# A change to a kernel

A Trainium2 kernel in Tile for eight cores. Each change is traced through the code before it is run; then its result is given, and at the end why.

## The inputs

From the reference program:

~~~python
kernel_name = 'mk_seq_preln_d2_jaxref_r8_dfd815'
~~~

The reference program's inputs, by name, type and shape, before any split over the cores:

~~~text
L0_attn_x: bfloat16 [1, 2048, 128]
L0_attn_Wq: bfloat16 [16, 128]
L0_attn_bq: bfloat16 [16]
L0_attn_Wk: bfloat16 [16, 128]
L0_attn_bk: bfloat16 [16]
L0_attn_Wv: bfloat16 [128, 128]
L0_attn_bv: bfloat16 [128]
L0_attn_gamma: bfloat16 [1]
L0_ffn_gate_w: bfloat16 [128, 64]
L0_ffn_gate_bias: bfloat16 [64]
L0_ffn_all_gate_proj: bfloat16 [64, 128, 96]
L0_ffn_all_up_proj: bfloat16 [64, 128, 96]
L0_ffn_all_down_proj: bfloat16 [64, 96, 128]
L0_ffn_sh_gate: bfloat16 [128, 192]
L0_ffn_sh_up: bfloat16 [128, 192]
L0_ffn_sh_down: bfloat16 [192, 128]
L1_attn_W_off: bfloat16 [128, 64]
L1_attn_b_off: bfloat16 [64]
L1_attn_W_attn: bfloat16 [128, 32]
L1_attn_b_attn: bfloat16 [32]
L1_attn_W_out: bfloat16 [128, 128]
L1_attn_b_out: bfloat16 [128]
L1_ffn_gate_w: bfloat16 [8, 128]
L1_ffn_gate_up_proj: bfloat16 [8, 1024, 128]
L1_ffn_down_proj: bfloat16 [8, 128, 512]
~~~

## The kernel

This version passes the check below.

~~~python
import concourse.bass as bass
from concourse import mybir
F32 = mybir.dt.float32
F32R = mybir.dt.float32r
BF16 = mybir.dt.bfloat16
FP16 = mybir.dt.float16
I32 = mybir.dt.int32
AF = mybir.ActivationFunctionType
ALU = mybir.AluOpType
AX = mybir.AxisListType
ET = mybir.EngineType
EPS = 1e-5
def input_shard_spec():
    return {}
def kernel(tc, ins, outs):
    nc = tc.nc
    out = outs[0]
    V, S, T, G = nc.vector, nc.scalar, nc.tensor, nc.gpsimd
    x = ins["L0_attn_x"]
    with (
        tc.sbuf_pool(name="const", bufs=1) as cp,
        tc.sbuf_pool(name="work", bufs=2) as wp,
        tc.sbuf_pool(name="small", bufs=2) as sp,
        tc.psum_pool(name="ps", bufs=1) as pp,
        tc.manual_schedule(engines={ET.PE, ET.Activation, ET.DVE, ET.Pool, ET.SP}),
    ):
        def big(shape=None):
            return pp.tile(shape or [128, 2, 512], F32, tag="big", bufs=3, name="big")
        def sm(shape, dt=F32):
            return pp.tile(shape, dt, tag="sm", bufs=2, name="sm")
        S.preload_act_table_set("natural_log_exp_and_others")
        pid = S.partition_id()
        xT = cp.tile([128, 1, 2048], BF16, name="xT")
        nc.sync.dma_start_transpose(xT[:], x[0, :, :])
        xo = cp.tile([128, 2, 128], BF16, name="xo")
        S.dma_start(out=xo[:], in_=x[0, bass.ds(pid * 256, 256), :].rearrange("(a p) d -> p a d", p=128))
        wqk = cp.tile([16, 2, 128], BF16, name="wqk")
        nc.sync.dma_start(out=wqk[:, 1, :], in_=ins["L0_attn_Wk"][:, :])
        nc.sync.dma_start(out=wqk[:, 0, :], in_=ins["L0_attn_Wq"][:, :])
        bqk = cp.tile([16, 2], BF16, name="bqk")
        nc.sync.dma_start(out=bqk[:, 1:2], in_=ins["L0_attn_bk"][:].unsqueeze(1))
        nc.sync.dma_start(out=bqk[:, 0:1], in_=ins["L0_attn_bq"][:].unsqueeze(1))
        wv = cp.tile([128, 128], BF16, name="wv")
        S.dma_start(out=wv[:], in_=ins["L0_attn_Wv"][:, :])
        oneb = cp.tile([128, 128], BF16, name="oneb")
        V.memset(oneb[:], 1.0)
        def warm(n):
            pw = sm([128, 128])
            for _ in range(n):
                T.matmul(pw[:], oneb[:], oneb[:], start=True, stop=True)
        warm(33)
        ones32 = cp.tile([128, 128], F32, name="ones32")
        G.memset(ones32[:], 1.0)
        id32 = cp.tile([128, 128], F32, name="id32")
        G.affine_select(id32[:], ones32[:], [[-1, 128]], ALU.is_equal, 0.0, base=0, channel_multiplier=1)
        wT = cp.tile([128, 2, 4, 32], BF16, name="wT")
        G.memset(wT[:], 0.0)
        rep = cp.tile([16, 4, 32], BF16, name="rep")
        G.memset(rep[:], 0.0)
        neg4 = cp.tile([128, 128], BF16, name="neg4")
        G.memset(neg4[:], 0.0)
        kz = cp.tile([128, 4, 512], BF16, name="kz")
        G.memset(kz[:], 0.0)
        Va = cp.tile([128, 16, 8, 17], BF16, name="Va")
        G.memset(Va[:, :, :, 16:17], 1.0)
        bvb = cp.tile([128, 128], BF16, name="bvb")
        G.dma_start(out=bvb[:], in_=ins["L0_attn_bv"][:].partition_broadcast(128))
        gam = cp.tile([128, 1], BF16, name="gam")
        G.dma_start(out=gam[:], in_=ins["L0_attn_gamma"][:].partition_broadcast(128))
        gwb = cp.tile([128, 64], BF16, name="gwb")
        G.dma_start(out=gwb[:], in_=ins["L0_ffn_gate_w"][:, :])
        gbb = cp.tile([128, 64], BF16, name="gbb")
        G.dma_start(out=gbb[:], in_=ins["L0_ffn_gate_bias"][:].partition_broadcast(128))
        gam32 = cp.tile([128, 1], F32, name="gam32")
        gw32 = cp.tile([128, 64], F32, name="gw32")
        gbb2 = cp.tile([128, 64], F32, name="gbb2")
        onec = cp.tile([128, 128], BF16, name="onec")
        V.memset(onec[:], 1.0 / 128)
        epst = cp.tile([128, 1], F32, name="epst")
        V.memset(epst[:], EPS)
        cmat = cp.tile([128, 128], BF16, name="cmat")
        V.tensor_scalar(cmat[:], id32[:], -1.0 / 128, None, ALU.add)
        idb = cp.tile([128, 128], BF16, name="idb")
        V.tensor_copy(idb[:], id32[:])
        V.tensor_copy(rep[:, :, 0:16], id32[0:16, 0:16].unsqueeze(1).broadcast_to([16, 4, 16]))
        idh = cp.tile([128, 128], FP16, name="idh")
        V.tensor_scalar(idh[:], id32[:], 4.0, None, ALU.mult)
        hmask = cp.tile([128, 8], F32, name="hmask")
        V.tensor_reduce(hmask[:], id32[:].rearrange("p (c a b) -> p a c b", c=4, b=2)[:, 0:8], AX.XY, ALU.add)
        hmB = cp.tile([128, 8, 128], BF16, name="hmB")
        V.tensor_copy(hmB[:], hmask[:].unsqueeze(2).broadcast_to([128, 8, 128]))
        V.memset(neg4[0:1, :], -4.0)
        sc = 0.2 / 2 ** 0.5
        wqkc = cp.tile([16, 2, 128], BF16, name="wqkc")
        ws = sp.tile([16, 2], F32, name="ws")
        V.tensor_reduce(ws[:], wqk[:], AX.X, ALU.add)
        V.tensor_scalar(ws[:], ws[:], 1.0 / 128, None, ALU.mult)
        V.tensor_scalar(wqkc[:, 1, :], wqk[:, 1, :], ws[:, 1:2], None, ALU.subtract)
        V.tensor_scalar(wqkc[:, 0, :], wqk[:, 0, :], ws[:, 0:1], sc, ALU.subtract, ALU.mult)
        wvc = cp.tile([128, 128], BF16, name="wvc")
        wvT = cp.tile([128, 128], BF16, name="wvT")
        wvs = sp.tile([128, 1], F32, name="wvs")
        sq = wp.tile([128, 2048], BF16, name="sq", tag="A", bufs=1)
        sqo = cp.tile([128, 256], BF16, name="sqo")
        xoT = cp.tile([128, 256], BF16, name="xoT")
        xcs = [sm([128, 512]), sm([128, 512]), big(), big()]
        for c in range(4):
            xc = xcs[c][:] if c < 2 else xcs[c][:, 0, :]
            T.matmul(xc, cmat[:], xT[:, 0, c * 512:(c + 1) * 512], start=True, stop=True)
            S.activation(sq[:, c * 512:(c + 1) * 512], xc, AF.Square)
        pt = pp.tile([128, 256], BF16, tag="sm", bufs=2, name="pto")
        for hf in range(2):
            T.transpose(pt[:, hf * 128:(hf + 1) * 128], xo[:, hf, :], idb[:])
        V.tensor_copy(xoT[:], pt[:])
        V.tensor_reduce(wvs[:], wv[:], AX.X, ALU.add)
        V.tensor_scalar(wvs[:], wvs[:], 1.0 / 128, None, ALU.mult)
        V.tensor_scalar(wvc[:], wv[:], wvs[:], None, ALU.subtract)
        bo = sm([128, 512])
        T.matmul(bo[:, 0:256], cmat[:], xoT[:], start=True, stop=True)
        S.activation(sqo[:], bo[:, 0:256], AF.Square)
        kvv = big()
        T.matmul(kvv[:, 1, 0:2], rep[:].rearrange("p a b -> p (a b)"), bqk[:], start=True, stop=True)
        for c in range(4):
            T.matmul(kvv[32 * c:32 * c + 32, 0, :], onec[:, 0:32], sq[:, c * 512:(c + 1) * 512], start=True, stop=True, tile_position=(0, 32 * c))
        lnk = wp.tile([128, 512], F32, name="lnk", tag="hid", bufs=4)
        S.activation(lnk[:], kvv[:, 0, :], AF.Ln, bias=epst[:])
        S.activation(lnk[:], lnk[:], AF.Exp, scale=-0.5)
        pt = sm([128, 2, 16], BF16)
        T.transpose(pt[:, 0, :], wqkc[:, 0, :], idb[0:16, 0:16])
        T.transpose(pt[:, 1, :], wqkc[:, 1, :], idb[0:16, 0:16])
        V.tensor_copy(wT[:, :, :, 0:16], pt[:].unsqueeze(2).broadcast_to([128, 2, 4, 16]))
        bqk32 = cp.tile([128, 2], F32, name="bqk32")
        V.tensor_scalar(bqk32[:, 0:1], kvv[:, 1, 0:1], sc, None, ALU.mult)
        V.tensor_copy(bqk32[:, 1:2], kvv[:, 1, 1:2])
        ptv = pp.tile([128, 128], BF16, tag="sm", bufs=2, name="ptv")
        T.transpose(ptv[:], wvc[:], idb[:])
        V.tensor_copy(wvT[:], ptv[:])
        kv = sm([128, 512])
        for c in range(4):
            T.matmul(kv[32 * c:32 * c + 32, :], wT[:, 1, 0, :], xT[:, 0, c * 512:(c + 1) * 512], start=True, stop=True, tile_position=(0, 32 * c))
        bo2 = big()
        T.matmul(bo2[:, 0, 0:256], onec[:], sqo[:], start=True, stop=True)
        T.matmul(bo2[:, 0, 256:512], wT[:, 0].rearrange("p a b -> p (a b)"), xoT[:], start=True, stop=True)
        lno = wp.tile([128, 256], F32, name="lno", tag="hid", bufs=4)
        S.activation(lno[:], bo2[:, 0, 0:256], AF.Ln, bias=epst[:])
        S.activation(lno[:], lno[:], AF.Exp, scale=-0.5)
        pv = sm([128, 16])
        for j in range(16):
            T.matmul(pv[:, j:j + 1], sq[:, j * 128:(j + 1) * 128], onec[:, 0:1], start=(j == 0), stop=(j == 15), skip_group_check=True)
        rc = cp.tile([128, 16], F32, name="rc")
        S.activation(rc[:], pv[:, 0:16], AF.Ln, bias=epst[:])
        S.activation(rc[:], rc[:], AF.Exp, scale=-0.5)
        kf = wp.tile([128, 512], F32, name="kf", tag="hid", bufs=4)
        V.tensor_tensor(kf[:], kv[:], lnk[:], ALU.mult)
        def kzw(c, act):
            rs = slice(32 * c, 32 * c + 16)
            if act:
                S.activation(kz[rs, c, :], kf[rs, :], AF.Identity, bias=bqk32[rs, 1:2])
            else:
                V.tensor_scalar(kz[rs, c, :], kf[rs, :], bqk32[rs, 1:2], None, ALU.add)
        kab = sp.tile([128, 1], F32, name="kab")
        V.tensor_reduce(kab[:], kf[:], AX.X, ALU.max, apply_absolute_value=True)
        bka = sp.tile([16, 1], F32, name="bka")
        V.scalar_tensor_tensor(bka[:], bqk32[0:16, 1:2], -1.0, bqk32[0:16, 1:2], ALU.mult, ALU.max)
        kzw(0, False)
        kzw(1, True)
        for c in (2, 3):
            G.tensor_scalar(kz[32 * c:32 * c + 16, c, :], kf[32 * c:32 * c + 16, :], bqk32[32 * c:32 * c + 16, 1:2], None, ALU.add)
        pk = sm([1, 128])
        T.transpose(pk[:], kab[:], id32[:])
        qf = wp.tile([128, 256], F32, name="qf", tag="hid", bufs=4)
        V.tensor_tensor(qf[:], bo2[:, 0, 256:512], lno[:], ALU.mult)
        qT = cp.tile([128, 256], BF16, name="qT")
        V.tensor_scalar(qT[:], qf[:], bqk32[:, 0:1], None, ALU.add)
        qz = cp.tile([128, 8, 256], BF16, name="qz")
        def q_blocks(hf):
            ms = slice(hf * 128, (hf + 1) * 128)
            V.tensor_tensor(qz[:, :, ms], hmB[:], qT[:, ms].unsqueeze(1).broadcast_to([128, 8, 128]), ALU.mult)
        kr = sp.tile([1, 32], F32, name="kr")
        V.tensor_reduce(kr[:], pk[:].rearrange("p (c r) -> p r c", c=4), AX.X, ALU.max)
        q_blocks(0)
        pk2 = sm([16, 1])
        T.matmul(pk2[:], kr[:, 0:16], ones32[0:1, 0:1], start=True, stop=True)
        warm(10)
        Cq = cp.tile([128, 8, 256], BF16, name="Cq")
        PATH_A = {0, 1}
        tiles = [(hf, nt) for hf in range(2) for nt in range(16)]
        st_ = {}
        def score(i):
            hf, nt = tiles[i]
            s = big()
            st_[i] = [s, None, None]
            c, j = divmod(nt, 4)
            for b in range(2):
                T.matmul(s[:, b, :], kz[:, c, j * 128:(j + 1) * 128], qz[:, 4 * b:4 * b + 4, hf * 128:(hf + 1) * 128], start=True, stop=True)
        def relu(i):
            hf, nt = tiles[i]
            s = st_[i][0]
            r = wp.tile([128, 2, 512], FP16, name="relu", tag="t2k", bufs=3)
            st_[i][1] = r
            if i in PATH_A:
                S.activation(r[:], s[:], AF.Relu)
            else:
                V.scalar_tensor_tensor(r[:].rearrange("p a (h m) -> p (a h) m", m=128), s[:].rearrange("p a (h m) -> p (a h) m", m=128), 0.0, Cq[:, :, hf * 128:(hf + 1) * 128], ALU.max, ALU.subtract)
        for i in range(3):
            score(i)
        relu(0)
        relu(1)
        kmx = sp.tile([16, 1], F32, name="kmx")
        V.tensor_scalar(kmx[:], pk2[:], bka[:], 1.25 * 1.02, ALU.add, ALU.mult)
        hk = cp.tile([16, 8, 128], BF16, name="hk")
        V.tensor_scalar(hk[:], hmB[0:16], kmx[:], None, ALU.mult)
        qa = cp.tile([16, 256], BF16, name="qa")
        V.scalar_tensor_tensor(qa[:], qT[0:16], -1.0, qT[0:16], ALU.mult, ALU.max)
        def shift(hf):
            ms = slice(hf * 128, (hf + 1) * 128)
            for k in range(2):
                yield "P"
                b = sm([128, 4, 128])
                for h in range(4):
                    T.matmul(b[:, h, :], hk[:, 4 * k + h, :], qa[:, ms], start=(h == 0), stop=(h == 3), skip_group_check=True)
                if hf == 0:
                    yield "V"
                    V.tensor_scalar(Cq[:, 4 * k:4 * k + 4, ms], b[:], -18.75, 13.0, ALU.add, ALU.max)
                else:
                    yield "A"
                    S.activation(Cq[:, 4 * k:4 * k + 4, ms], b[:], AF.Copy)
                    G.tensor_scalar(Cq[:, 4 * k:4 * k + 4, ms], Cq[:, 4 * k:4 * k + 4, ms], -18.75, 13.0, ALU.add, ALU.max)
        def q_second():
            yield "V"
            G.tensor_tensor(qz[:, :, 128:256], hmB[:], qT[:, 128:256].unsqueeze(1).broadcast_to([128, 8, 128]), ALU.mult)
        for _ in shift(0):
            pass
        warm(14)
        relu(2)
        def values(c):
            vr = sm([128, 4, 8, 16])
            for j in range(4):
                n = c * 4 + j
                T.matmul(vr[:, j].rearrange("p a b -> p (a b)"), xT[:, 0, n * 128:(n + 1) * 128], wvT[:], start=(j == 0), stop=(j == 3), skip_group_check=True)
            for j in range(4):
                n = c * 4 + j
                S.activation(Va[:, n, :, 0:16], vr[:, j], AF.Copy, scale=rc[:, n:n + 1])
        Wg = cp.tile([128, 6144], BF16, name="Wg")
        Wu = cp.tile([128, 6144], BF16, name="Wu")
        Wd = cp.tile([128, 48, 128], BF16, name="Wd")
        shg = cp.tile([128, 192], BF16, name="shg")
        shu = cp.tile([128, 192], BF16, name="shu")
        shd = cp.tile([96, 2, 128], BF16, name="shd")
        def weight_loads():
            q = nc.sync
            q.dma_start(out=shg[:], in_=ins["L0_ffn_sh_gate"][:, :])
            q.dma_start(out=shu[:], in_=ins["L0_ffn_sh_up"][:, :])
            q.dma_start(out=shd[:], in_=ins["L0_ffn_sh_down"][:, :].rearrange("(a p) d -> p a d", a=2))
            q.dma_start(out=Wg[:].rearrange("p (e h) -> p e h", h=96), in_=ins["L0_ffn_all_gate_proj"][:, :, :].rearrange("e d h -> d e h"))
            q.dma_start(out=Wu[:].rearrange("p (e h) -> p e h", h=96), in_=ins["L0_ffn_all_up_proj"][:, :, :].rearrange("e d h -> d e h"))
            q.dma_start(out=Wd[:], in_=ins["L0_ffn_all_down_proj"][:, :, :].rearrange("e h d -> (e h) d").rearrange("(p c) d -> p c d", c=48))
        gup = cp.tile([128, 1, 8192], BF16, name="gup")
        dnT = cp.tile([128, 4, 1024], BF16, name="dnT")
        woff = cp.tile([128, 64], BF16, name="woff")
        wat = cp.tile([128, 32], BF16, name="wat")
        boff = cp.tile([128, 96], BF16, name="boff")
        wout = cp.tile([128, 128], BF16, name="wout")
        boutb = cp.tile([128, 128], BF16, name="boutb")
        gw1 = cp.tile([8, 128], BF16, name="gw1")
        wcat = cp.tile([128, 64], BF16, name="wcat")
        wcc = cp.tile([128, 64], F32, name="wcc")
        bcat = cp.tile([128, 64], F32, name="bcat")
        g1T = cp.tile([128, 8], F32, name="g1T")
        wsum = cp.tile([128, 128], F32, name="wsum")
        iota16 = cp.tile([128, 32, 16], BF16, name="iota16")
        iota8 = cp.tile([128, 32, 8], F32, name="iota8")
        m8c = cp.tile([128, 8], F32, name="m8c")
        blk = cp.tile([128, 8], F32, name="blk")
        sel = cp.tile([128, 8, 16], F32, name="sel")
        XB = cp.tile([128, 8, 8], F32, name="XB")
        def late_loads():
            q = nc.sync
            q.dma_start(out=woff[:], in_=ins["L1_attn_W_off"][:, :])
            q.dma_start(out=wat[:], in_=ins["L1_attn_W_attn"][:, :])
            q.dma_start(out=boff[:, 0:64], in_=ins["L1_attn_b_off"][:].partition_broadcast(128))
            q.dma_start(out=boff[:, 64:96], in_=ins["L1_attn_b_attn"][:].partition_broadcast(128))
            q.dma_start(out=wout[:], in_=ins["L1_attn_W_out"][:, :])
            q.dma_start(out=boutb[:], in_=ins["L1_attn_b_out"][:].partition_broadcast(128))
            q.dma_start(out=gw1[:], in_=ins["L1_ffn_gate_w"][:, :])
            q.dma_start_transpose(gup[:], ins["L1_ffn_gate_up_proj"][:, :, :].rearrange("e i d -> (e i) d"))
            q.dma_start_transpose(dnT[:], ins["L1_ffn_down_proj"][:, :, :].rearrange("e d i -> (e d) i"))
            G.tensor_copy(wcat[:, 0:32], woff[:].rearrange("p (a b) -> p a b", b=2)[:, :, 0])
            G.tensor_copy(wcat[:, 32:64], wat[:])
            G.tensor_copy(bcat[:, 0:32], boff[:, 0:64].rearrange("p (a b) -> p a b", b=2)[:, :, 0])
            G.tensor_copy(bcat[:, 32:64], boff[:, 64:96])
            def fold(dst, src, n):
                while n > 1:
                    n //= 2
                    o = dst if n == 1 else wp.tile(list(src.shape[:2]) + [n], F32, name=f"fold{src.shape[1]}_{n}", bufs=1)[:]
                    G.tensor_tensor(o, src[:, :, 0:n], src[:, :, n:2 * n], ALU.add)
                    src = o
            fold(m8c[:].unsqueeze(2), id32[:].rearrange("p (q b) -> p b q", b=8), 16)
            fold(blk[:].unsqueeze(2), id32[:].rearrange("p (j a) -> p j a", a=16), 16)
            fold(sel[:, 0, :].unsqueeze(2), id32[:].rearrange("p (a b) -> p a b", b=8), 8)
            G.tensor_copy(sel[:, 1:8, :], sel[:, 0:1, :].broadcast_to([128, 7, 16]))
            G.iota(iota16[:], [[0, 32], [1, 16]], base=0, channel_multiplier=0, allow_small_or_imprecise_dtypes=True)
            G.iota(iota8[:], [[0, 32], [1, 8]], base=0, channel_multiplier=0, allow_small_or_imprecise_dtypes=True)
        def late_consts():
            yield "P"
            p = sm([128, 192])
            T.matmul(p[:, 0:128], oneb[:], wout[:], start=True, stop=False, skip_group_check=True)
            T.matmul(p[:, 128:192], cmat[:], wcat[:], start=False, stop=True, skip_group_check=True)
            yield "V"
            V.tensor_copy(wsum[:], p[:, 0:128])
            V.tensor_copy(wcc[:], p[:, 128:192])
            yield "P"
            p2 = sm([128, 8], BF16)
            T.transpose(p2[:], gw1[:], idb[0:8, 0:8])
            yield "V"
            V.tensor_copy(g1T[:], p2[:])
        base = cp.tile([128, 2, 128], F32, name="base")
        mhalf = cp.tile([128, 1], F32, name="mhalf")
        G.memset(mhalf[:], -0.5)
        def residual():
            yield "V"
            G.tensor_copy(gam32[:], gam[:])
            G.tensor_copy(gw32[:], gwb[:])
            G.tensor_scalar(gbb2[:], gbb[:], 2.0, 1.0, ALU.mult, ALU.add)
            for hf in range(2):
                t = sp.tile([128, 128], F32, name="xnr")
                yield "V"
                mv, rs = stats(xo[:, hf, :])
                G.tensor_scalar(t[:], xo[:, hf, :], mv[:, 0:1], rs[:], ALU.subtract, ALU.mult)
                G.tensor_tensor(t[:], t[:], xo[:, hf, :], ALU.add)
                G.tensor_scalar(base[:, hf, :], bvb[:], gam32[:], 1.0, ALU.mult, ALU.mult)
                G.tensor_tensor(base[:, hf, :], base[:, hf, :], t[:], ALU.add)
        def stats(src):
            st = sp.tile([128, 6], F32, name="bst")
            V.bn_stats(st[:], src)
            mv = sp.tile([128, 2], F32, name="mv")
            V.bn_aggr(mv[:], st[:])
            rs = sp.tile([128, 1], F32, name="rs")
            G.tensor_scalar(rs[:], mv[:, 1:2], EPS, None, ALU.add)
            G.tensor_tensor(rs[:], rs[:], mhalf[:], ALU.pow)
            return mv, rs
        x1 = cp.tile([128, 2, 128], F32, name="x1")
        xn1T = [cp.tile([128, 128], FP16, name=f"xn1T{hf}") for hf in range(2)]
        Mx = cp.tile([128, 2, 128], F32, name="Mx")
        Oacc = {}
        cnt = cp.tile([128, 2], F32, name="cnt")
        def post(hf, expset):
            O = Oacc[hf]
            yield "V"
            rec = sp.tile([128, 8], F32, name="rec")
            V.tensor_scalar(rec[:], O[:, :, 16], 1e-30, None, ALU.max)
            V.reciprocal(rec[:], rec[:])
            V.tensor_scalar(rec[:], rec[:], gam32[:], None, ALU.mult)
            yield "V"
            t = sp.tile([128, 8, 16], F32, name="ot")
            V.tensor_tensor(t[:], O[:, :, 0:16], rec[:].unsqueeze(2).broadcast_to([128, 8, 16]), ALU.mult)
            good = sp.tile([128, 8], F32, name="good")
            V.tensor_scalar(good[:], O[:, :, 16], 1e-30, None, ALU.is_ge)
            yield "V"
            V.tensor_tensor(x1[:, hf, :], t[:].rearrange("p a b -> p (a b)"), base[:, hf, :], ALU.add)
            yield "V"
            mv, rs = stats(x1[:, hf, :])
            V.tensor_reduce(cnt[:, hf:hf + 1], good[:], AX.X, ALU.add)
            yield "W"
            yield "V"
            xn = sp.tile([128, 128], F32, name="xn")
            V.tensor_scalar(xn[:], x1[:, hf, :], mv[:, 0:1], rs[:], ALU.subtract, ALU.mult)
            yield "P"
            pt = sm([128, 128])
            T.transpose(pt[:], xn[:], id32[:])
            yield "V"
            t32 = sp.tile([128, 128], F32, name="t32")
            V.tensor_copy(t32[:], pt[:])
            G.tensor_copy(xn1T[hf][:], t32[:])
            yield "P"
            lg = sm([128, 64])
            T.matmul(lg[:], t32[:], gw32[:], start=True, stop=True)
            yield "A"
            sc_ = sp.tile([128, 64], F32, name="sgs")
            bi = sp.tile([128, 64], F32, name="sgb")
            if expset:
                S.activation(sc_[:], lg[:], AF.Exp, scale=-1.0)
                yield "V"
                V.tensor_scalar(sc_[:], sc_[:], 1.0, None, ALU.add)
                V.reciprocal(sc_[:], sc_[:])
                yield "V"
                V.tensor_tensor(bi[:], sc_[:], gbb[:], ALU.add)
            else:
                S.activation(sc_[:], lg[:], AF.Tanh, scale=0.5)
                yield "V"
                V.tensor_tensor(bi[:], sc_[:], gbb2[:], ALU.add)
                V.tensor_scalar(sc_[:], sc_[:], 1.0, None, ALU.add)
            yield "V"
            m8 = sp.tile([128, 8], F32, name="m8")
            V.max(m8[:], bi[:])
            yield "V"
            mk = sp.tile([128, 64], F32, name="mk")
            ssum = sp.tile([128, 1], F32, name="ssum")
            V.scalar_tensor_tensor(mk[:], bi[:], m8[:, 5:6], sc_[:], ALU.is_ge, ALU.mult, accum_out=ssum[:])
            yield "V"
            V.tensor_scalar(ssum[:], ssum[:], 1e-20 if expset else 2e-20, None, ALU.add)
            V.reciprocal(ssum[:], ssum[:])
            yield "V"
            mk2 = sp.tile([128, 64, 2], F32, name="mk2")
            V.tensor_scalar(mk2[:], mk[:].unsqueeze(2).broadcast_to([128, 64, 2]), ssum[:], 2.5, ALU.mult, ALU.mult)
            yield "P"
            pm = sm([128, 128])
            T.transpose(pm[:], mk2[:].rearrange("p a b -> p (a b)"), id32[:])
            yield "A"
            S.activation(Mx[:, hf, :], pm[:], AF.Copy)
        flag = cp.tile([1, 1], I32, name="flag")
        fval = []
        def make_flag():
            yield "P"
            p = sm([1, 1])
            for j in range(2):
                T.matmul(p[:], ones32[:, 0:1], cnt[:, j:j + 1], start=(j == 0), stop=(j == 1))
            yield "V"
            V.tensor_copy(flag[:], p[:])
            yield "W"
            yield "W"
            yield "W"
            fval.append(nc.values_load(flag[:], engines=[ET.PE, ET.Activation, ET.DVE, ET.Pool, ET.SP], min_val=0, max_val=2048))
        def ident(i):
            hf, nt = tiles[i]
            s, r, _ = st_[i]
            for b in range(2):
                T.matmul(s[:, b, :], idh[:], r[:, b, :], start=False, stop=True, skip_group_check=True)
                if i in PATH_A:
                    T.matmul(s[:, b, :], neg4[:], Cq[:, 4 * b:4 * b + 4, hf * 128:(hf + 1) * 128], start=False, stop=True, skip_group_check=True)
        def expo(i):
            s = st_[i][0]
            P = wp.tile([128, 8, 128], BF16, name="P", tag="p2k", bufs=3)
            S.activation(P[:].rearrange("p a b -> p (a b)"), s[:].rearrange("p a b -> p (a b)"), AF.Exp)
            st_[i][2] = P
        def av(i):
            hf, nt = tiles[i]
            if nt == 0:
                Oacc[hf] = sm([128, 8, 17])
            P = st_[i][2]
            for h in range(8):
                T.matmul(Oacc[hf][:, h, :], P[:, h, :], Va[:, nt, h, :], start=(nt == 0 and h == 0), stop=(nt == 15), skip_group_check=True)
        late_loads()
        weight_loads()
        side = []
        def pump(tag, n=1):
            while n and side:
                head = side[0]
                if head[1] is None:
                    head[1] = next(head[0], "")
                if not head[1]:
                    side.pop(0)
                    continue
                if head[1] != tag:
                    return
                head[1] = next(head[0], "")
                n -= 1
        def add(*gens):
            side.extend([g, None] for g in gens)
        def flush():
            while side:
                pump(side[0][1] or "")
        x2 = cp.tile([128, 2, 128], F32, name="x2")
        x3 = cp.tile([128, 2, 128], F32, name="x3")
        ob = cp.tile([128, 2, 128], BF16, name="ob")
        x0row = cp.tile([1, 128], F32, name="x0row")
        x0all = cp.tile([1, 8, 128], F32, name="x0all")
        x2b = cp.tile([128, 2, 128], F32, name="x2b")
        facc = {}
        l1out = {}
        filled = [0]
        def fill(b):
            filled[0] += 1
            for _ in range(1 if filled[0] < 6 or filled[0] > 16 else 0):
                T.matmul(b[:, 0].rearrange("p a b -> p (a b)"), oneb[:], Wg[:, 0:512], start=True, stop=True)
        def gu0(hf, g):
            b = big([128, 2, 4, 128])
            fill(b)
            n, rows = (4, 128) if g else (2, 96)
            for j in range(n):
                for s, W, Wsh in ((0, Wg, shg), (1, Wu, shu)):
                    lhs = W[:].rearrange("p (r c) -> p c r", c=48)[:, (g - 1) * 4 + j, :] if g else Wsh[:, j * 96:(j + 1) * 96]
                    T.matmul(b[0:rows, s, j, :], lhs, xn1T[hf][:], start=(j == 0), stop=(j == n - 1), skip_group_check=True)
            return b
        POOL_G = [{1, 2, 4, 5, 7, 8, 10}, set(range(1, 12))]
        def act0(hf, g, b):
            n, rows = (4, 128) if g else (2, 96)
            t = wp.tile([128, 4, 128], F32, name="silu", tag="t2k", bufs=3)
            S.activation(t[0:rows, 0:n], b[0:rows, 0, 0:n], AF.Silu)
            return t
        def mid0(hf, g, b, t):
            n, rows = (4, 128) if g else (2, 96)
            h = wp.tile([128, 4, 128], FP16, name="hid", tag="hid", bufs=4)
            if g == 0:
                V.tensor_tensor(h[0:rows, 0:n], b[0:rows, 1, 0:n], t[0:rows, 0:n], ALU.mult)
            else:
                v = wp.tile([128, 4, 128], F32, name="vv", tag="p2k", bufs=3)
                V.tensor_tensor(v[:], b[:, 1], t[:], ALU.mult)
                eng = G if g in POOL_G[hf] else V
                eng.tensor_tensor(h[:], v[:], Mx[:, hf, :].unsqueeze(1).broadcast_to([128, 4, 128]), ALU.mult)
            return h
        def dn0(hf, g, h):
            n, rows = (4, 128) if g else (2, 96)
            if g == 0:
                facc[hf] = sm([128, 128])
            if hf == 0 and g == 12:
                pw = sm([128, 512])
                for _ in range(4):
                    T.matmul(pw[:], oneb[:], Wg[:, 0:512], start=True, stop=True)
            for j in range(n):
                rhs = Wd[:, (g - 1) * 4 + j, :] if g else shd[:, j, :]
                T.matmul(facc[hf][:], h[0:rows, j, :], rhs, start=(g == 0 and j == 0), stop=(g == 12 and j == n - 1), skip_group_check=True)
            if g == 12:
                if hf == 0:
                    V.tensor_tensor(x2[:, hf, :], x1[:, hf, :], facc[hf][:], ALU.add)
                else:
                    add(l1_chain(hf))
        def gu1(hf, e):
            b = big([128, 2, 4, 128])
            fill(b)
            tb = l1out[hf][0]
            for s in range(2):
                for j in range(4):
                    c0 = e * 1024 + s * 512 + j * 128
                    T.matmul(b[:, s, j, :], gup[:, 0, c0:c0 + 128], tb[:], start=(j == 0), stop=(j == 3), skip_group_check=True)
            return b
        def act1(hf, e, b):
            t = wp.tile([128, 4, 128], F32, name="silu", tag="t2k", bufs=3)
            S.activation(t[:], b[:, 0], AF.Silu)
            return t
        def mid1(hf, e, b, t):
            h = wp.tile([128, 4, 128], FP16, name="hid1", tag="hid", bufs=4)
            if (hf, e) in ((0, 1), (0, 3), (0, 5)):
                u = wp.tile([128, 4, 128], F32, name="vv", tag="p2k", bufs=3)
                S.activation(u[:], b[:, 1], AF.Copy)
                G.tensor_tensor(h[:], u[:], t[:], ALU.mult)
            else:
                V.tensor_tensor(h[:], b[:, 1], t[:], ALU.mult)
            return h
        oall = cp.tile([128, 2, 8, 128], BF16, name="oall")
        GROUPS = {0: [(0, 4), (4, 8)], 1: [(0, 2), (2, 4), (4, 6), (6, 7), (7, 8)]}
        def share(hf):
            with tc.collective(replica_groups=[list(range(8))], shared_outs=[oall[:, hf]], sems=1) as cc:
                (recv,) = cc.sems
                cc.remote_dma_broadcast_einops(oall[:, hf], ob[:, hf, :], remote_sem=recv, repeat="R p f -> S p R f")
                cc.wait_inc(recv, 16, acquire=[oall[:, hf]])
            nc.sync.dma_start(out=out[0, :, :].rearrange("(r a p) d -> a p r d", r=8, p=128)[hf], in_=oall[:, hf])
        def dn1(hf, e, h):
            lo, hi = next(r for r in GROUPS[hf] if r[0] <= e < r[1])
            if e == lo:
                facc[hf] = sm([128, 4, 128])
            a = facc[hf]
            for j in range(4):
                T.matmul(a[:, e - lo, :], h[:, j, :], dnT[:, j, e * 128:(e + 1) * 128], start=(e == lo and j == 0), stop=(e == hi - 1 and j == 3), skip_group_check=True)
            if e == hi - 1:
                cb = l1out[hf][1]
                for ee in range(lo, hi):
                    res = x3[:, hf, :] if ee == 0 else facc[("r", hf)]
                    nres = ob[:, hf, :] if ee == 7 else sp.tile([128, 128], F32, name="res")[:]
                    if hf == 0 or e < 6:
                        sc1 = sp.tile([128, 128], F32, name="sc1", bufs=4)
                        S.activation(sc1[:], a[:, ee - lo, :], AF.Copy, scale=cb[:, ee:ee + 1])
                        G.tensor_tensor(nres, sc1[:], res, ALU.add)
                    else:
                        V.scalar_tensor_tensor(nres, a[:, ee - lo, :], cb[:, ee:ee + 1], res, ALU.mult, ALU.add)
                    facc[("r", hf)] = nres
                if e == 7:
                    share(hf)
        fns = {0: (gu0, act0, mid0, dn0), 1: (gu1, act1, mid1, dn1)}
        def stream(units, lag, nv, pre=()):
            n = len(units)
            bs, ts, hs = {}, {}, {}
            g = a = m = d = 0
            for b in pre:
                bs[g] = b
                g += 1
            def call(f, k, *args):
                layer, hf, e = units[k]
                return fns[layer][f](hf, e, *args)
            def feed():
                nonlocal g, d
                while g < n and g < m + 3 and (units[g][0] == 0 or units[g][1] in l1out):
                    if units[g] == (1, 1, 0):
                        if m < g:
                            return
                        while d < m:
                            call(3, d, hs.pop(d))
                            d += 1
                    bs[g] = call(0, g)
                    g += 1
            while d < n:
                feed()
                did = False
                while a < g and a <= m + 1:
                    ts[a] = call(1, a, bs[a])
                    a += 1
                pump("A", 2)
                if m < a:
                    hs[m] = call(2, m, bs.pop(m), ts.pop(m))
                    m += 1
                    did = True
                pump("V", nv if m < n and units[m - 1][0] else min(nv, 4))
                pump("W")
                feed()
                while d < m and (m - d > (lag if units[d][0] == 0 else 2) or not did or (m == g < n) or (m < n and units[m][0] == 1 and units[d][0] == 0)):
                    call(3, d, hs.pop(d))
                    d += 1
                    did = True
                pump("P", 2)
        ccx = {}
        def l1_chain(hf):
            yield "V"
            if hf == 1:
                V.tensor_tensor(x2[:, hf, :], x1[:, hf, :], facc[hf][:], ALU.add)
            mv, rs = stats(x2[:, hf, :])
            yield "P"
            pt = sm([128, 128])
            T.transpose(pt[:], x2[:, hf, :], id32[:])
            yield "A"
            t32 = sp.tile([128, 128], F32, name="t32")
            S.activation(t32[:], pt[:], AF.Copy)
            if hf == 0:
                yield "V"
                V.tensor_scalar(x0row[:], x2[0:1, hf, :], mv[0:1, 0:1], rs[0:1, :], ALU.subtract, ALU.mult)
                with tc.collective(replica_groups=[list(range(8))], shared_outs=[x0all[:]], sems=1) as cc:
                    (recv,) = cc.sems
                    cc.remote_dma_broadcast_einops(x0all[:], x0row[:], remote_sem=recv, repeat="R p f -> S p R f")
                    cc.wait_inc(recv, 16, acquire=[x0all[:]])
            yield "P"
            zp = sm([128, 64])
            T.matmul(zp[:], t32[:], wcc[:], start=True, stop=True)
            G.tensor_tensor(x2b[:, hf, :], x2[:, hf, :], boutb[:], ALU.add)
            yield "V"
            z = sp.tile([128, 64], F32, name="z")
            V.scalar_tensor_tensor(z[:], zp[:], rs[:], bcat[:], ALU.mult, ALU.add)
            lg = z[:, 32:64].rearrange("p (h q) -> p h q", q=4)
            mx = sp.tile([128, 8], F32, name="mx")
            V.tensor_reduce(mx[:], lg, AX.X, ALU.max)
            yield "V"
            off = sp.tile([128, 32], F32, name="off")
            V.tensor_scalar(off[:], z[:, 0:32], -128.0, 127.0, ALU.max, ALU.min)
            d = sp.tile([128, 8, 4], F32, name="dd")
            V.tensor_tensor(d[:], lg, mx[:].unsqueeze(2).broadcast_to([128, 8, 4]), ALU.subtract)
            yield "V"
            a = sp.tile([128, 32], F32, name="ia")
            V.scalar_tensor_tensor(a[:], off[:], -1.0, off[:], ALU.mult, ALU.max)
            sg = sp.tile([128, 32], F32, name="sg")
            V.tensor_scalar(sg[:], off[:], 0.0, -2.0, ALU.is_lt, ALU.mult)
            yield "V"
            ii = sp.tile([128, 32], I32, name="ii")
            V.tensor_copy(ii[:], a[:])
            yield "A"
            th = sp.tile([128, 8, 4], F32, name="th")
            S.activation(th[:], d[:], AF.Tanh, scale=0.5)
            yield "V"
            gt = sp.tile([128, 32], F32, name="gt")
            V.tensor_tensor(gt[:], ii[:], a[:], ALU.is_gt)
            de = sp.tile([128, 8, 4], F32, name="de")
            V.tensor_scalar(de[:], th[:], -1.0, 1.0, ALU.mult, ALU.add)
            yield "V"
            fl = sp.tile([128, 32], F32, name="fl")
            V.tensor_tensor(fl[:], ii[:], gt[:], ALU.subtract)
            V.reciprocal(de[:], de[:])
            yield "V"
            i2 = sp.tile([128, 32], I32, name="i2")
            V.scalar_tensor_tensor(i2[:], sg[:], 1.0, fl[:], ALU.add, ALU.mult)
            e = sp.tile([128, 8, 4], F32, name="ee")
            V.scalar_tensor_tensor(e[:], th[:], 1.0, de[:], ALU.add, ALU.mult)
            yield "V"
            ih = sp.tile([128, 32], I32, name="ih")
            V.tensor_scalar(ih[:], i2[:], 120, 3, ALU.bitwise_and, ALU.logical_shift_right)
            il = sp.tile([128, 32], I32, name="il")
            V.tensor_scalar(il[:], i2[:], 7, None, ALU.bitwise_and)
            yield "V"
            fh = sp.tile([128, 32], BF16, name="fh")
            V.tensor_copy(fh[:], ih[:])
            flb = sp.tile([128, 32], F32, name="flb32")
            V.tensor_copy(flb[:], il[:])
            yield "V"
            H = wp.tile([128, 32, 16], BF16, name="H16", bufs=1)
            V.tensor_tensor(H[:], iota16[:], fh[:].unsqueeze(2).broadcast_to([128, 32, 16]), ALU.is_equal)
            yield "P"
            pq = sm([128, 4, 128], BF16)
            for c in range(4):
                T.transpose(pq[:, c, :], H[:, 8 * c:8 * c + 8, :].rearrange("p j a -> p (j a)"), idb[:])
            yield "A"
            HT = wp.tile([128, 4, 128], F32, name="HT", bufs=1)
            S.activation(HT[:], pq[:], AF.Copy)
            yield "V"
            V.tensor_reduce(mx[:], e[:], AX.X, ALU.add)
            V.reciprocal(mx[:], mx[:])
            if hf == 0:
                yield "P"
                p = sm([128, 8, 8])
                T.matmul(p[:].rearrange("p a b -> p (a b)"), x0all[0:1, 0, :], ones32[0:1, 0:64], start=True, stop=True)
            yield "V"
            w = sp.tile([128, 32], F32, name="wsm")
            V.tensor_tensor(w[:].rearrange("p (h q) -> p h q", q=4), e[:], mx[:].unsqueeze(2).broadcast_to([128, 8, 4]), ALU.mult)
            L = wp.tile([128, 32, 8], F32, name="L8", bufs=1)
            eng = G if hf else V
            V.tensor_tensor(L[:], iota8[:], flb[:].unsqueeze(2).broadcast_to([128, 32, 8]), ALU.is_equal)
            if hf == 0:
                x8 = sp.tile([128, 8, 8], F32, name="x8")
                V.tensor_tensor(x8[:], p[:], m8c[:].unsqueeze(1).broadcast_to([128, 8, 8]), ALU.mult)
                yield "P"
                p = sm([128, 8, 8])
                T.matmul(p[:].rearrange("p a b -> p (a b)"), sel[:].rearrange("p a b -> p (a b)"), x8[:].rearrange("p a b -> p (a b)"), start=True, stop=True)
                yield "V"
            eng.tensor_tensor(L[:], L[:], w[:].unsqueeze(2).broadcast_to([128, 32, 8]), ALU.mult)
            if hf == 0:
                V.tensor_tensor(XB[:], p[:], blk[:].unsqueeze(2).broadcast_to([128, 8, 8]), ALU.mult)
            yield "P"
            pg = sm([128, 32, 8])
            for c in range(4):
                T.matmul(pg[:, 8 * c:8 * c + 8, :], HT[:, c, :], XB[:], start=(c == 0), stop=(c == 3), skip_group_check=True)
            yield "V"
            s_ = sp.tile([128, 1], F32, name="s_")
            V.scalar_tensor_tensor(L[:], pg[:], 1.0, L[:], ALU.mult, ALU.mult, accum_out=s_[:])
            yield "V"
            V.scalar_tensor_tensor(x3[:, hf, :], wsum[:], s_[:], x2b[:, hf, :], ALU.mult, ALU.add)
            yield "V"
            mv, rs = stats(x3[:, hf, :])
            yield "W"
            yield "V"
            xn = sp.tile([128, 128], F32, name="xn")
            V.tensor_scalar(xn[:], x3[:, hf, :], mv[:, 0:1], rs[:], ALU.subtract, ALU.mult)
            yield "P"
            pt = sm([128, 512])
            if hf == 1:
                for _ in range(5):
                    T.matmul(pt[:], oneb[:], Wg[:, 0:512], start=True, stop=True)
            pt = pt[:, 0:128]
            T.transpose(pt, xn[:], id32[:])
            yield "V"
            tb = sp.tile([128, 128], FP16, name="xn3T")
            V.tensor_copy(tb[:], pt)
            l1out[hf] = [tb, None]
            t32 = sp.tile([128, 128], F32, name="t32")
            S.activation(t32[:], pt, AF.Copy)
            yield "P"
            lg = sm([128, 8])
            T.matmul(lg[:], t32[:], g1T[:], start=True, stop=True)
            yield "V"
            l = sp.tile([128, 8], F32, name="l8")
            V.tensor_copy(l[:], lg[:])
            yield "V"
            m8 = sp.tile([128, 8], F32, name="m8")
            V.max(m8[:], l[:])
            yield "V"
            b = sp.tile([128, 1], F32, name="b1")
            V.tensor_scalar(b[:], m8[:, 0:1], m8[:, 1:2], -0.5, ALU.add, ALU.mult)
            yield "A"
            th = sp.tile([128, 8], F32, name="th8")
            S.activation(th[:], l[:], AF.Tanh, bias=b[:])
            yield "V"
            V.tensor_scalar(th[:], th[:], 0.5, 0.5, ALU.mult, ALU.add)
            yield "V"
            cb = sp.tile([128, 8], F32, name="cb")
            V.scalar_tensor_tensor(cb[:], l[:], m8[:, 1:2], th[:], ALU.is_ge, ALU.mult)
            l1out[hf][1] = cb
        values(0)
        add(q_second(), shift(1), residual(), late_consts())
        pre = []
        for i in range(33):
            if i < 32:
                ident(i)
                expo(i)
                if i > 6:
                    pump("A")
            if i == 0:
                values(1)
            if 3 <= i + 2 < 32:
                score(i + 2)
                if i > 6:
                    pump("P")
                relu(i + 2)
                if i > 6:
                    pump("V", 2 if 16 < i < 24 else 1)
            pump("W")
            if i >= 31:
                pre.append(gu0(0, i - 31))
            if i >= 1:
                av(i - 1)
            if i in (2, 5):
                values(2 if i == 2 else 3)
            elif i == 16:
                add(post(0, True))
        flush()
        S.preload_act_table_set("silu_and_others")
        add(post(1, False), make_flag())
        pump("V", 5)
        stream([(0, 0, g) for g in range(13)], 3, 2, pre)
        flush()
        with tc.If(fval[0] < 2048):
            kzf = kz[:].rearrange("p a b -> p (a b)")
            for hf in range(2):
                ms = slice(hf * 128, (hf + 1) * 128)
                with tc.For_i(0, 8) as h:
                    m2 = sp.tile([128, 2], F32, name="m2")
                    for k in range(2):
                        b = big()
                        for j in range(2):
                            T.matmul(b[:, j, :], qz[:, bass.ds(h, 1), ms], kz[:, 2 * k + j, :], start=True, stop=True)
                        V.tensor_reduce(m2[:, k:k + 1], b[:], AX.XY, ALU.max)
                    m1 = sp.tile([128, 1], F32, name="m1")
                    V.tensor_tensor(m1[:], m2[:, 0:1], m2[:, 1:2], ALU.max)
                    m0 = sp.tile([128, 1], F32, name="m0")
                    V.tensor_scalar(m0[:], m1[:], 0.0, None, ALU.max)
                    V.scalar_tensor_tensor(m1[:], m1[:], 0.25, m0[:], ALU.mult, ALU.add)
                    dg = sp.tile([128, 128], F32, name="dg")
                    V.tensor_scalar(dg[:], id32[:], m1[:], None, ALU.mult)
                    b = big()
                    T.matmul(b[:, 0, 0:128], ones32[:], dg[:], start=True, stop=True)
                    V.tensor_copy(Cq[:, bass.ds(h, 1), ms].rearrange("p a b -> p (a b)"), b[:, 0, 0:128])
            for hf in range(2):
                ms = slice(hf * 128, (hf + 1) * 128)
                O = sm([128, 8, 17])
                Oacc[hf] = O
                T.matmul(O[:], neg4[32:64, :], Va[32:64, 0], start=True, stop=True)
                with tc.For_i(0, 16) as nt:
                    b = big()
                    for k in range(2):
                        T.matmul(b[:, k, :], kzf[:, bass.ds(nt * 128, 128)], qz[:, 4 * k:4 * k + 4, ms], start=True, stop=True)
                    r = wp.tile([128, 2, 512], FP16, name="relu", tag="t2k", bufs=3)
                    V.scalar_tensor_tensor(r[:].rearrange("p a (h m) -> p (a h) m", m=128), b[:].rearrange("p a (h m) -> p (a h) m", m=128), 0.0, Cq[:, :, ms], ALU.max, ALU.subtract)
                    for k in range(2):
                        T.matmul(b[:, k, :], idh[:], r[:, k, :], start=False, stop=True, skip_group_check=True)
                    P = wp.tile([128, 8, 128], BF16, name="P", tag="p2k", bufs=3)
                    S.activation(P[:].rearrange("p a b -> p (a b)"), b[:].rearrange("p a b -> p (a b)"), AF.Exp)
                    for h in range(8):
                        T.matmul(O[:, h, :], P[:, h, :], Va[:, bass.ds(nt, 1), h, :], start=False, stop=True, skip_group_check=True)
                for _ in post(hf, True):
                    pass
            b = gu0(0, 0)
            dn0(0, 0, mid0(0, 0, b, act0(0, 0, b)))
            with tc.For_i(0, 12) as g:
                b = big([128, 2, 4, 128])
                for k, W in ((0, Wg), (1, Wu)):
                    for j in range(4):
                        lhs = W[:].rearrange("p (r c) -> p c r", c=48)[:, bass.ds(g * 4 + j, 1), :]
                        T.matmul(b[:, k, j, :], lhs, xn1T[0][:], start=(j == 0), stop=(j == 3), skip_group_check=True)
                h = mid0(0, 1, b, act0(0, 1, b))
                for j in range(4):
                    T.matmul(facc[0][:], h[:, j, :], Wd[:, bass.ds(g * 4 + j, 1), :], start=False, stop=True, skip_group_check=True)
            V.tensor_tensor(x2[:, 0, :], x1[:, 0, :], facc[0][:], ALU.add)
        add(l1_chain(0))
        stream([(0, 1, g) for g in range(13)] + [(1, 0, e) for e in range(8)] + [(1, 1, e) for e in range(8)], 3, 6)
~~~

## The check

Each version is built for the chip and then run in the instruction-level simulator with its race detector on. The run must end, and the outputs must be finite and agree with the reference within bounds. A version can fail by a data race, a semaphore race, a deadlock, NaN or inf, wrong values, a read of memory that it has not written, or a refusal by the build. The simulator fills memory that was never written with NaN and refuses most reads of bytes that still belong to an earlier tile. Tile gives a tile its slot at its first write; tiles of one tag take their slots in the order in which the code first writes them, while other ready work may be reordered; a deadlock over slots is found when the kernel is built.

## Change 1, to the kernel above

~~~diff
--- before.py
+++ after.py
@@ -274,6 +274,7 @@
         blk = cp.tile([128, 8], F32, name="blk")
         sel = cp.tile([128, 8, 16], F32, name="sel")
         XB = cp.tile([128, 8, 8], F32, name="XB")
+        XH = cp.tile([128, 2, 8, 8], FP16, name="XH")
         def late_loads():
             q = nc.sync
             q.dma_start(out=woff[:], in_=ins["L1_attn_W_off"][:, :])
@@ -471,7 +472,7 @@
         filled = [0]
         def fill(b):
             filled[0] += 1
-            for _ in range(1 if filled[0] < 6 or filled[0] > 16 else 0):
+            for _ in range(1 if filled[0] < 6 or 16 < filled[0] < 29 else 0):
                 T.matmul(b[:, 0].rearrange("p a b -> p (a b)"), oneb[:], Wg[:, 0:512], start=True, stop=True)
         def gu0(hf, g):
             b = big([128, 2, 4, 128])
@@ -553,18 +554,31 @@
             for j in range(4):
                 T.matmul(a[:, e - lo, :], h[:, j, :], dnT[:, j, e * 128:(e + 1) * 128], start=(e == lo and j == 0), stop=(e == hi - 1 and j == 3), skip_group_check=True)
             if e == hi - 1:
+                if hf == 0 and hi == 4:
+                    for _ in combine(hf, lo, hi, a):
+                        pass
+                elif hf == 0 or e < 6:
+                    add(combine(hf, lo, hi, a))
+                else:
+                    flush()
+                    cb = l1out[hf][1]
+                    for ee in range(lo, hi):
+                        nres = ob[:, hf, :] if ee == 7 else sp.tile([128, 128], F32, name="res")[:]
+                        V.scalar_tensor_tensor(nres, a[:, ee - lo, :], cb[:, ee:ee + 1], facc[("r", hf)], ALU.mult, ALU.add)
+                        facc[("r", hf)] = nres
+                    if e == 7:
+                        share(hf)
+        def combine(hf, lo, hi, a):
+            for ee in range(lo, hi):
+                yield "A"
                 cb = l1out[hf][1]
-                for ee in range(lo, hi):
-                    res = x3[:, hf, :] if ee == 0 else facc[("r", hf)]
-                    nres = ob[:, hf, :] if ee == 7 else sp.tile([128, 128], F32, name="res")[:]
-                    if hf == 0 or e < 6:
-                        sc1 = sp.tile([128, 128], F32, name="sc1", bufs=4)
-                        S.activation(sc1[:], a[:, ee - lo, :], AF.Copy, scale=cb[:, ee:ee + 1])
-                        G.tensor_tensor(nres, sc1[:], res, ALU.add)
-                    else:
-                        V.scalar_tensor_tensor(nres, a[:, ee - lo, :], cb[:, ee:ee + 1], res, ALU.mult, ALU.add)
-                    facc[("r", hf)] = nres
-                if e == 7:
+                res = x3[:, hf, :] if ee == 0 else facc[("r", hf)]
+                nres = ob[:, hf, :] if ee == 7 else sp.tile([128, 128], F32, name="res")[:]
+                sc1 = sp.tile([128, 128], F32, name="sc1", bufs=4)
+                S.activation(sc1[:], a[:, ee - lo, :], AF.Copy, scale=cb[:, ee:ee + 1])
+                G.tensor_tensor(nres, sc1[:], res, ALU.add)
+                facc[("r", hf)] = nres
+                if ee == 7:
                     share(hf)
         fns = {0: (gu0, act0, mid0, dn0), 1: (gu1, act1, mid1, dn1)}
         def stream(units, lag, nv, pre=()):
@@ -601,6 +615,8 @@
                     did = True
                 pump("V", nv if m < n and units[m - 1][0] else min(nv, 4))
                 pump("W")
+                if units[max(m - 1, 0)][0]:
+                    pump("P", 2)
                 feed()
                 while d < m and (m - d > (lag if units[d][0] == 0 else 2) or not did or (m == g < n) or (m < n and units[m][0] == 1 and units[d][0] == 0)):
                     call(3, d, hs.pop(d))
@@ -684,7 +700,7 @@
             for c in range(4):
                 T.transpose(pq[:, c, :], H[:, 8 * c:8 * c + 8, :].rearrange("p j a -> p (j a)"), idb[:])
             yield "A"
-            HT = wp.tile([128, 4, 128], F32, name="HT", bufs=1)
+            HT = wp.tile([128, 4, 128], BF16, name="HT", bufs=1)
             S.activation(HT[:], pq[:], AF.Copy)
             yield "V"
             V.tensor_reduce(mx[:], e[:], AX.X, ALU.add)
@@ -709,10 +725,15 @@
             eng.tensor_tensor(L[:], L[:], w[:].unsqueeze(2).broadcast_to([128, 32, 8]), ALU.mult)
             if hf == 0:
                 V.tensor_tensor(XB[:], p[:], blk[:].unsqueeze(2).broadcast_to([128, 8, 8]), ALU.mult)
+                yield "V"
+                V.tensor_copy(XH[:, 0], XB[:])
+                yield "V"
+                V.tensor_tensor(XH[:, 1], XB[:], XH[:, 0], ALU.subtract)
             yield "P"
             pg = sm([128, 32, 8])
             for c in range(4):
-                T.matmul(pg[:, 8 * c:8 * c + 8, :], HT[:, c, :], XB[:], start=(c == 0), stop=(c == 3), skip_group_check=True)
+                for k in range(2):
+                    T.matmul(pg[:, 8 * c:8 * c + 8, :], HT[:, c, :], XH[:, k], start=(c == 0 and k == 0), stop=(c == 3 and k == 1), skip_group_check=True)
             yield "V"
             s_ = sp.tile([128, 1], F32, name="s_")
             V.scalar_tensor_tensor(L[:], pg[:], 1.0, L[:], ALU.mult, ALU.mult, accum_out=s_[:])
@@ -727,7 +748,7 @@
             yield "P"
             pt = sm([128, 512])
             if hf == 1:
-                for _ in range(5):
+                for _ in range(3):
                     T.matmul(pt[:], oneb[:], Wg[:, 0:512], start=True, stop=True)
             pt = pt[:, 0:128]
             T.transpose(pt, xn[:], id32[:])
~~~

### Trace

1. The hunks in order.
   - `XH`: new const tile [128,2,8,8] FP16, 256 B per partition.
   - `fill`: its dummy matmul stops once `filled[0]` reaches 29.
   - `dn1`: the group end runs `combine` at once, queues it with `add`, or runs `flush()` and then the Vector form. `combine` yields "A" per expert and touches `sm`, `sc1`, `res`, `ob` and `share`.
   - `stream`: an extra `pump("P", 2)` after layer-1 mids.
   - `HT`: F32 becomes BF16.
   - Chain 0: two "V" steps write `XH`. The `pg` matmul takes two passes over `XH[:, k]`.
   - Warm matmuls before the last transpose: 5 become 3.

2. Space and `fill`. `XH` adds 256 B, and `HT` goes from 2048 to 1024 B, so SBUF use shrinks. For `fill`, does a later matmul rely on the dummy's write? In `gu1`, `start=(j == 0)` opens bank s=0 and bank s=1 separately ([128,2,4,128] F32 is two 2 KiB banks). All 512 columns are written by j=0..3 and no flag relies on the dummy. Counts 6..16 already ran without it.

3. `XH` and `HT` values. `HT` holds a transposed one-hot of 0 and 1, exact in BF16. `XH[:, 0]` is XB rounded to FP16 and `XH[:, 1]` is the remainder, so the sum keeps about 22 bits, and the normalised row sits well inside FP16 range. Does a BF16 stationary with an FP16 moving operand appear elsewhere? `gu0` already pairs BF16 `W` with FP16 `xn1T`. Shapes: K=128, M=128, N=64.

4. `pg` flags. (c=0,k=0) has start, which clears the bank's bits and writes columns 0..63. (0,1) finds those bits set and adds. (1,0) finds columns 64..127 clear and overwrites; (1,1) adds; (3,1) ends likewise. The Trainium skill's PSUM page describes this rule: without `first_mm`, add where the bit is set and overwrite where clear. 256 F32 columns are 1 KiB, inside one bank. The sums are right.

5. `XH` is written only for hf=0. Is it written before chain 1 reads it? `side` is popped from the front only, and `l1_chain(1)` is added by `dn0(1, 12)` behind chain 0. Chain 0's "V" steps therefore precede in code, and Tile orders the read after the write.

6. Does `combine` starve the two `sm` slots? This is the main question: a queued `combine` keeps its PSUM group alive. The last stream has units 0..12 of layer 0, 13..20 = (1,0,e), 21..28 = (1,1,e). Trips are numbered by the value of m after the mid.
   - Chain 0 at 4 "V" per trip: `pg` at trip 8, the stats and "W" at 9, `pt` at 10, `l1out[0]` at 11, `cb` at 13. Unit 13 needs m=11, so it is fed on time. Layer-0 `facc[1]` holds one slot; chain tiles follow each other in the other. The two `p` tiles and `pg` are each read before the next is written.
   - Trip 13: all layer-0 downs drain and chain 1 joins.

7. Chain 1 with the extra "P" pump.
   - Trip 14: x2 reads `facc[1]`, then `pt` is written. Trip 15: `t32`, then `zp`. Trip 16: z is read; `dn1(0,0)` takes a slot (A0).
   - Trip 17: six "V" to H, then `pq`. Trip 18: `HT` reads `pq`, then `pg`. Trip 19: `pg` is read through stats, "W" passes, and `dn1(0,3)` combines A0 at once (`cb` of hf 0 exists since trip 13).
   - Trip 20: `pt` [128,512]; `dn1(0,4)` takes A1 in the slot A0 left. Trip 21: `tb` and `t32` read `pt`, then `lg` takes that slot. `feed` meets (1,1,0) with m=21=g, runs `dn1(0,5..7)` into A1 and queues combine(0,4,8).
   Live tiles are never more than two.

8. Does `dn1(1,0)` then find a slot, or does PE block on a reader placed later on Act? Trip 22: `l` reads `lg`, freeing it; "V" runs on to the "A" tag. Trip 23: `th8`, then `cb`; chain 1 ends and combine(0) is head. Trip 24: `pump("A", 2)` does experts 4 and 5, then `dn1(1,0)` takes B0 in `lg`'s slot beside A1. Trip 25: experts 6 and 7, `share(0)`, A1 freed; `dn1(1,1)` queues combine(1,0,2). No wait closes on itself here.

9. The remaining groups. Trip 26: both experts of B0, then `dn1(1,2)` takes B1. Trip 27: combine(1,2,4) queued. Trip 28: done, then `dn1(1,4)` takes B2. Trip 29 (m=29=n): `dn1(1,5)` queues combine(1,4,6). Trip 30: "A" pumps experts 4 and 5; `not did` lets `dn1(1,6)` take B3, `flush()` finds nothing, Vector adds. Trip 31: `dn1(1,7)`, then `share(1)`. Nothing is left in `side`, so both shares are emitted, share 0 before share 1 as before.

10. Names and values in `combine`. Is `l1out[1][1]` set when a queued hf=1 combine runs? It is behind chain 1, which stores `cb` at trip 23. `facc[("r", hf)]` is keyed by hf and updated in expert order, and the Vector form at e=6 reads it after expert 5 was pumped at trip 30. `a` is a parameter, so a new `facc[1]` does not replace it. `res` has two slots: ee3 waits while ee4 is written, then ee3 is free. `sc1` has four, each read by the next Pool op. `ob[:, 0]` is written at ee 7 just before `share`. For ee=0, `x3` is used as before.

11. Calls inside generators. Could `flush()` in `dn1` re-enter a running generator? `dn1` is called from `stream`'s `call`, never from within a pumped generator. `units[max(m - 1, 0)]` stays within 0..28.

12. Does the earlier "P" pump put PE behind an Act item that needs later PE work? `lg` at trip 21 waits for `t32` on Act, queued after act1(0,7), whose `gu1` is earlier on PE. Dropping two warm matmuls leaves the transpose writing the columns that are read.

13. Weighing. No fault was found. The riskiest new access is the deferred read of A1 by combine(0,4,8), closed by `pump("A", 2)` emptying it at trips 24 and 25 while B0 uses the slot freed at trip 22. The internals of `tc.collective` are not printed, but its calls keep their order. The forecast is that the version passes.

Verdict before the run: it passes the check (chance of passing: 87 in 100).

### Result

The version passed the check.

## Why change 1 passed

A near version deadlocked:

~~~text
concourse.bass_interp.DeadlockException: Deadlock detected!
Tile sm_2284 (needed by I-2285, InstMatmult from kernel.py::760) is waiting for a slot of tag 'sm' (without tag= or offset=, a tile's tag is its name) of pool 'ps' (bufs=2); all of that tag's slots are held by sm_2155, sm_2273.
If the tiles on a line above must be live at the same time, raise bufs= for their tag or give some of them another tag.
Core 0, ins I-2286, InstMatmult from kernel.py::555 deadlocked waiting for instruction I-2285, InstMatmult from kernel.py::760 to start in instruction I-2286
[cut]
~~~

From that version to this one:

~~~diff
--- before.py
+++ after.py
@@ -555,5 +555,8 @@
                 T.matmul(a[:, e - lo, :], h[:, j, :], dnT[:, j, e * 128:(e + 1) * 128], start=(e == lo and j == 0), stop=(e == hi - 1 and j == 3), skip_group_check=True)
             if e == hi - 1:
-                if hf == 0 or e < 6:
+                if hf == 0 and hi == 4:
+                    for _ in combine(hf, lo, hi, a):
+                        pass
+                elif hf == 0 or e < 6:
                     add(combine(hf, lo, hi, a))
                 else:
~~~

The `sm` tag has two slots, and the place where the near version broke was group (0,4) of half 0. Its tile, taken by `dn1` at `e == lo`, is freed only when `combine` reads it. At that point `l1_chain(1)` is head of `side`, and `pump` serves only the head.

This version runs `for _ in combine(hf, lo, hi, a)` at once when `hf == 0 and hi == 4`, so the slot is free before `dn1(0,4)` takes the next group. `cb` is ready, because chain 0 has ended.

The near version queued this combine behind chain 1. The two group tiles then filled the tag. By the hunk headers the `lg` matmul is line 763 of this version, so it is line 760 of the near version, which lacks three lines above it: sm_2284 is `lg = sm([128, 8])` and I-2285 its matmul. Counting one number per tile and per instruction, sm_2273 as group (4,8), its four matmuls, the mid, `tb` and `t32` lead exactly to sm_2284. The only other `sm` tile still unread there is group (0,4), so that is sm_2155. Chain 1 could not finish without `lg`, and the combine that would free a slot stood behind chain 1. I-2286, the next `dn1` matmul, waited behind it on PE.

Group (4,8) may still be queued: with group (0,4) gone, `lg` has the other slot, and chain 1 ends. The slot rule is in the message.

On a chip. No chip run of this version is shown, and a pass in the simulator leaves that open.

The trace in hindsight. The forecast was right. Step 7 decided it: "`dn1(0,3)` combines A0 at once" at trip 19, before `pt`, A1 and `lg`. Recounting `stream` gives the same trips: `pt` and A1 at 20, `lg` then `dn1(0,5..7)` at 21, chain 1's end at 23, A1 emptied at 24 and 25.



The trace did not say what queueing that group would do; the near run shows it. The result settles, for the simulator, that the slot order of steps 6 to 9 does not deadlock, and the precision of `XH` and BF16 `HT` in step 3. The inside of `tc.collective`, left open in step 13, caused no failure in this run.

To carry over. When the read that frees a PSUM tile moves into an in-order work queue, count the tag's slots until that read is reached, and check that no item ahead of it in the queue needs a slot which only that read can free.
